# A change to a kernel

A Trainium2 kernel in raw Bass. Each change is traced through the code before it is run; then its result is given, and at the end why.

## The inputs

From the reference program:

~~~python
kernel_name = 'mk_gnn_preln_d2_gnn_r8_3ab9ff'
~~~

The reference program's inputs, by name, type and shape:

~~~text
x: float32 [12500, 64]
src: int32 [400000]
dst: int32 [400000]
edge_attr_64: float32 [400000, 64]
edge_weight: float32 [400000]
L0_gnn_W: float32 [64, 64]
L0_gnn_b: float32 [64]
L1_gnn_global_attr: float32 [512, 64]
L1_gnn_W1: float32 [192, 64]
L1_gnn_b1: float32 [64]
L1_gnn_W2: float32 [64, 64]
L1_gnn_b2: float32 [64]
L1_gnn_W3: float32 [64, 64]
L1_gnn_b3: float32 [64]
L1_gnn_g1: float32 [64]
L1_gnn_bt1: float32 [64]
L1_gnn_g2: float32 [64]
L1_gnn_bt2: float32 [64]
L1_gnn_g3: float32 [64]
L1_gnn_bt3: float32 [64]
~~~

## The kernel

This version passes the check below. Parts that the changes do not touch are left out, as marked.

~~~python
import concourse.bass as bass
from concourse import mybir
from contextlib import ExitStack
N = 12500
E = 400000
D = 64
P = 128
B = -(-N // P)
LAST = N - (B - 1) * P
NPAD = B * P
W = D + 1
T = 25
TT = E // P
CS = TT // T
ST = 5
KS = T // ST
KB = ST * B
UB = 5
HU = 7
HV = 16
HT = 15
HP = -(-(TT + T) // HT) * HT
HG = 42 * HT
HS = -(-HP // HG)
HR = HU * HT
HC = HV * HT
TG = 13
CA = 77
EG = CA * P * TG
TA = 18
NT = (E - EG) // P
NB = NT // TA
SPAN = 7
KEY = SPAN * B
KH = KEY // 2
RA = TA * SPAN
BI = 5
NI = CS // UB - 2
XB = 2
TB = BI * TA
RB = max(CA, NB)
UNIT = 1024
UT = UNIT // P
NU = -(-E // UNIT)
NL = 35
LR = 7
PPC = 7
NP = 2 * NL * PPC + LR
PR = 7
ON_ACT = (1, 3, 5, 8, 10, 12)
LEAD = 3
AHEAD = PPC - 5
CW = -(-TG // 3)
BY_ACT = [n % (2 * PPC) in ON_ACT for n in range(2 * PPC + LEAD)]
MADE = [BY_ACT[0:n + 1].count(BY_ACT[n]) for n in range(2 * PPC + LEAD)]
A_BANK = [(0, 1, 2, 5, 7)[n % 5] for n in range(30)] + [0, 1, 2, 5, 0, 1]
A_PREV = [max([m for m in range(n) if A_BANK[m] == A_BANK[n]], default=None) for n in range(2 * TA)]
LAST_7 = max(n for n in range(2 * TA) if A_BANK[n] == 7)
P_BANK = [(2, 3, 5, 6, 7)[j % 5] for j in range(2 * PPC)]
P_BACK = [min(d for d in range(1, 2 * PPC + 1) if P_BANK[(j - d) % (2 * PPC)] == P_BANK[j]) for j in range(2 * PPC)]
NG = 7
GB = B // NG
GC = GB * D
GP = GB // 2
COLS = B // 2 * P
BAD = P - LAST
H0 = 4 * P
H1 = GC - H0
OUTSIDE = 16384.0
EPS = 1e-5
assert HU * HV >= B and HT % ST == 0
assert CS * T == TT and TT * P == E and EG + NB * TA * P == E and RA <= P and NB == BI * NI + 1 + XB and TB <= P and TA % 3 == 0
assert UB * (NI + 2) == CS and UB == BI and NP - LR + 2 >= NU + B - 1 and 2 * NL + 6 < CA
assert 2 * PPC % LR == 0 and 2 * PPC % PR == 0 and not BY_ACT[0] and CA % 2 == 1
def gnn_kernel(nc, x, src, dst, ea, ew, w0, b0, gattr, w1, b1, w2, b2, w3, b3, g1, bt1, g2, bt2, g3, bt3, out):
    f32, bf16, f16, i32 = mybir.dt.float32, mybir.dt.bfloat16, mybir.dt.float16, mybir.dt.int32
    ALU, ACT, AX = mybir.AluOpType, mybir.ActivationFunctionType, mybir.AxisListType
# ... lines 78 to 85 left out
    h_tab = nc.dram_tensor("h_tab", [NPAD, D], f32).ap()
    sorted_d = nc.dram_tensor("sorted_d", [NU * UNIT, W], f32).ap()
    units_v = sorted_d.rearrange("(r j) d -> r (j d)", j=UT)
    base_d = nc.dram_tensor("base_d", [RB, 2], f32).ap()
    basei_d = nc.dram_tensor("basei_d", [RB, 2], i32).ap()
    cnt_d = nc.dram_tensor("cnt_d", [1, NPAD], f32).ap()
    rec_d = nc.dram_tensor("rec_d", [1, NPAD], f32).ap()
    ctx = ExitStack()
    with ctx:
        def sb(name, shape, dt=f32):
            return ctx.enter_context(nc.sbuf_tensor(name, shape, dt))
        def sem(name):
            return ctx.enter_context(nc.semaphore(name))
        VT = sb("VT", [P, (B + 1) * P])
        AT = sb("AT", [P, (B + 1) * P])
        Hs = sb("Hs", [P, B * D])
        S1 = sb("S1", [P, HP // 2 + 1 + UB * T * W])
        A = VT[:, 0:B * RA]
        A_out = A.rearrange("p (h r) -> p h r", r=RA)
        X1 = Hs
        X2 = Hs
        DB = (HU + HV) * HG // 2
        dst_all = AT[0:CA, DB:DB + P * TG].bitcast(i32)
        dst_rest = AT[0:NB, DB + P * TG:DB + P * TG + P * TA].bitcast(i32)
        EB = HP // 2 + 1
# ... lines 111 to 115 left out
        LB = 2 * TG * D + TG * P
        ld = S1[:, LB:LB + LR * UT * W].rearrange("p (q t w) -> p q t w", q=LR, t=UT)
        PB = LB + LR * UT * W
# ... lines 119 to 122 left out
        cmask = AT[0:HR, 12230:12230 + HC]
        hots_u = [a[:, 0:HU * HG // 2].bitcast(bf16).rearrange("p (g k t) -> p g k t", k=HU, t=HT) for a in (VT, AT)]
        hots_v = [a[:, HU * HG // 2:DB].bitcast(bf16).rearrange("p (g k t) -> p g k t", k=HV, t=HT) for a in (VT, AT)]
        v_i = AT[:, DB:DB + TT].bitcast(i32)
        hi_i = VT[:, DB:DB + TT].bitcast(i32)
        v_b = VT[:, DB + TT:DB + TT + HP // 2 + 1].bitcast(bf16)[:, 0:HP]
        zrow = VT[0:NU * P - E // UT, 12100:12100 + UT * W]
        orow = VT[0:1, 11000:11000 + (B + 1) * ST]
        c1 = VT[0:B, 0:NP]
        c2 = VT[0:B, 1000:1000 + NP]
        Rl = AT[:, 0:COLS]
        sq_s = AT[:, COLS:2 * COLS]
        o_rows = VT[:, 0:NG * GC].rearrange("p (q n) -> p q n", q=NG)
        def pair_bufs(a):
            v = a.rearrange("p (k q n) -> p k q n", k=4, q=2)
            return v[:, 0], v[:, 1], v[:, 2], v[:, 3]
        hg1, xc1, sq1, hT1 = pair_bufs(VT[:, 3200:3200 + 8 * GC])
        hg2, xc2, sq2, hT2 = pair_bufs(S1[:, 0:8 * GC])
        csum = sb("csum", [HR, HV * ST])
        sel_u = sb("sel_u", [HR, HU])
# ... lines 143 to 151 left out
        O = sb("O", [P, KS, KB], f16)
# ... lines 153 to 168 left out
        ident = sb("ident", [P, P])
        fold = sb("fold", [P, P])
        before = sb("before", [P, P])
# ... lines 172 to 229 left out
        ct_i = S1[:, EB + 3300:EB + 3300 + HC].bitcast(i32)
        cmul = VT[0:HR, DB + 1000:DB + 1000 + HC]
        Wd = sb("Wd", [P, 5, P])
        Wo = sb("Wo", [D, P])
        w1c = sb("w1c", [D, P])
# ... lines 235 to 237 left out
        Ws = sb("Ws", [P, P])
        ln_s = sb("ln_s", [P, GB])
        ln_m = sb("ln_m", [P, GB])
        ln_v = sb("ln_v", [P, 2, GB])
        ln_r = sb("ln_r", [P, 2, GB])
        ln_q = sb("ln_q", [P, GB])
        eps_t = sb("eps_t", [P, 1])
        st = sb("st", [P, 16])
        bias = sb("bias", [P, 3])
        sums = sb("sums", [P, 16])
        PS = ctx.enter_context(nc.psum_tensor("PS", [P, 8 * 512], f32))
        def bank(n, width, parts_n=P):
            return PS[0:parts_n, n * 512:n * 512 + width]
        A_ps = [bank(n, KH) for n in A_BANK]
        rank_ps = [bank(4, KB), bank(7, KB)]
        MT_ps = [PS[n * D:(n + 1) * D, 5 * 512:5 * 512 + RA] for n in range(2)]
        MT_all = bank(5, RA)
        small_ps = PS[:, 3 * 512 + 448:3 * 512 + 464]
        M_ps = PS[0:RA, 3 * 512 + 128:3 * 512 + 192]
        aT_ps = bank(6, 5 * TB).rearrange("p (n t) -> p n t", t=TB)
        ab_ps = PS[0:RA, 6 * 512 + 5 * TB:6 * 512 + 5 * TB + BI]
        aw_ps = bank(3, P, D)
        iota_ps = bank(4, P)
        cnt_ps = bank(5, HC, HR)
        cntT_ps = bank(6, HU, HV * ST)
        ex_ps = bank(7, HV * ST, HU)
        tot_ps = PS[0:HU, 7 * 512 + 100:7 * 512 + 101]
        rb_ps = PS[0:HU, 7 * 512 + 102:7 * 512 + 103]
        row_ps = bank(4, (B + 1) * ST, 2)
        st_ps = PS[0:B, 6 * 512 + 20:6 * 512 + 22]
        cum_ps = PS[0:B, 6 * 512 + 16:6 * 512 + 17]
        beta_ps = bank(5, NP)
        dup_ps = bank(7, NP)
        win_ps = [bank(n, P) for n in (0, 1)]
        pair_ps = [bank(n, P, W) for n in P_BANK]
        f_ps = bank(7, P, D)
        T_ps = [PS[:, j * P:(j + 1) * P] for j in range(GP)]
        T_all = PS[:, 0:GC]
        V_ps = [PS[:, 1024 + j * P:1024 + (j + 1) * P] for j in range(GP)]
        V_all = PS[:, 1024:1024 + GC]
        Z_ps = [[bank(4, H0), bank(5, H1)], [bank(6, H0), bank(7, H1)]]
        E_ps = [[bank(5, H0), bank(6, H1)], [bank(2, H0), bank(3, H1)]]
        Y_ps = [PS[:, 0:GC], PS[:, 1024:1024 + GC]]
        s_in = sem("x_loaded")
        s_src = sem("src_loaded")
        s_w = sem("weights_loaded")
        s_da = sem("dst_loaded")
        s_zero = sem("zeros_ready")
        s_iota = sem("iotas_ready")
        s_const = sem("constants_ready")
        s_hi = sem("buckets_ready")
        s_hb = sem("buckets_narrowed")
        s_vb = sem("low_buckets_narrowed")
        s_hot = sem("digit_one_hots_ready")
        s_hp = sem("digit_one_hots_counted")
        s_cs2 = sem("streams_summed")
        s_ct = sem("digit_counts_product")
        s_ctT = sem("digit_counts_ready")
        s_ex = sem("row_prefixes_product")
        s_tu = sem("row_totals_ready")
# ... lines 298 to 364 left out
        s_ep = sem("edge_part_product")
        s_em = sem("edge_part_ready")
        s_na = sem("node_sums_added")
        s_a1 = sem("first_layer_activated")
        s_fok = sem("extra_buffers_free")
        s_fl = sem("extra_edges_loaded")
# ... lines 371 to 386 left out
        s_bp = sem("next_bias_product")
        s_wr = sem("next_weights_ready")
        s_b1 = sem("first_bias_ready")
        s_y = sem("normed_ready")
        s_yT = sem("normed_transposed")
        s_o = sem("out_rows_ready")
        s_out = [sem("out_stored_even"), sem("out_stored_odd")]
        cuts = [2 + (2 * UB - 2) * i // NG for i in range(NG + 1)]
        block = ctx.enter_context(nc.Block())
        @block.sync
        def _(sp):
            def load_rows(c, q):
                sp.dma_start(src_c[:, q, :], src_v[:, ds(c * T, T)]).then_inc(s_es[q], 16)
                sp.dma_start(es[:, q, :, 0:D],
                             ea_v[:, ds(c * T * D, T * D)].rearrange("p (t d) -> p t d", d=D)).then_inc(s_es[q], 16)
            def load_x(to):
                sp.dma_start(to[:, 0:(B - 1) * D].rearrange("p (b d) -> p b d", d=D),
                             x[0:(B - 1) * P, :].rearrange("(b p) d -> p b d", p=P)).then_inc(s_in, 16)
                sp.dma_start(to[0:LAST, (B - 1) * D:B * D], x[(B - 1) * P:N, :]).then_inc(s_in, 16)
            def load_batches(g, b, nb):
                sp.wait_ge(s_ak, g)
                for n in range(3):
                    a = tile_v[n][ds(b * TA, nb * TA), :]
                    sp.dma_start(arow_i[0:nb * TA, n, :], a.bitcast(i32) if n == 2 else a).then_inc(s_al, 16)
            def load_chunk(c, q):
                for to, a in zip((gsrc_i, gdst_i, gew), chunk_of):
                    sp.dma_start(to[:, q, 0:TG], a[ds(c * P, P), :]).then_inc(s_gm[q], 16)
            def refill(c, q, rounds):
                sp.wait_ge(s_sc[q], 16 * T * rounds)
                load_rows(c, q)
            sp.dma_start(src_i, src_v).then_inc(s_src, 16)
            sp.wait_ge(s_zero, 1)
            sp.dma_start(units_v[E // UT:NU * P, :], zrow).then_inc(s_da, 16)
            load_x(X1)
            for n, w in enumerate((w0, w1[0:D, :], w1[D:2 * D, :], w2, w3)):
                for o in (0, D):
                    sp.dma_start(Wd[o:o + D, n, o:o + D], w).then_inc(s_w, 16)
            sp.dma_start(Wo[:, D:P], w1[D:2 * D, :]).then_inc(s_w, 16)
            with nc.allow_non_contiguous_dma(reason="columns of 64 values"):
                for n, v in enumerate((b1, b2, b3, g1, g2, g3, bt1, bt2, bt3)):
                    for o in (0, D):
                        sp.dma_start(vecs[o:o + D, n:n + 1], v.rearrange("(d o) -> d o", o=1)).then_inc(s_w, 16)
                sp.dma_start(gcol[:, :], gattr[0:1, :].rearrange("o d -> d o")).then_inc(s_w, 16)
            for o in (0, D):
                sp.dma_start(w1c[:, o:o + D], w1[2 * D:3 * D, :]).then_inc(s_w, 16)
            sp.dma_start(brow[:, :], b0.rearrange("(o d) -> o d", o=1).broadcast_to([P, D])).then_inc(s_w, 16)
            load_chunk(0, 0)
            load_chunk(1, 1)
            for n in range(3):
                a = tile_v[n][0:TA, :]
                sp.dma_start(arow_i[0:TA, n, :], a.bitcast(i32) if n == 2 else a).then_inc(s_al, 16)
            sp.wait_ge(s_vb, 1)
            sp.wait_ge(s_const, 1)
# ... lines 440 to 444 left out
            for i in range(NG):
                if 0 < i <= UB:
                    refill(UB + i - 1, i - 1, 1)
                sp.wait_ge(s_Hs, i + 2)
                sp.dma_start(hv[:, i * GB:(i + 1) * GB, :],
                             Hs[:, i * GC:(i + 1) * GC].rearrange("p (b d) -> p b d", d=D)).then_inc(s_Ho[i % 2], 16)
                if i == 1:
                    sp.wait_ge(s_bs, 1)
# ... lines 453 to 469 left out
            def load_unit(p, q):
                r = sp.value_load(tau_i[0:1, ds(p, 1)], min_val=0, max_val=(NU - 1) * P)
                sp.dma_start(ld[:, q, :, :].rearrange("p t w -> p (t w)"), units_v[ds(r, P), :]).then_inc(s_ld[q], 16)
            def next_unit(p, q):
                sp.wait_ge(s_pp, p - LR + 1)
                load_unit(p, q)
            def next_chunk(c, q):
                sp.wait_ge(s_wp, c + 1)
                load_chunk(c, q)
            for p in range(LR):
                load_unit(p, p)
            with sp.Fori(0, NL) as i:
                for j in range(2 * PPC):
                    if j % PPC == AHEAD + 1:
                        next_chunk(2 * i + 2 + j // PPC, j // PPC)
                    next_unit(2 * PPC * i + LR + j, j % LR)
            for c in range(2 * NL + 2, CA):
                next_chunk(c, c % 2)
                if c == 2 * NL + 2:
                    sp.wait_ge(s_vt, 1)
                    sp.dma_start(cnt_d, VT[D:W, 0:NPAD]).then_inc(s_cs, 16)
                    sp.wait_ge(s_cs, 16)
                    sp.dma_start(cnt_s[:, :], cnt_d.rearrange("o (p f) -> (o p) f", p=P)).then_inc(s_cl, 16)
                    sp.wait_ge(s_rc, 1)
                    sp.dma_start(rec_d.rearrange("o (p f) -> (o p) f", p=P), cnt_s[:, :]).then_inc(s_rs, 16)
                    sp.wait_ge(s_rs, 16)
                    with nc.allow_non_contiguous_dma(reason="one row for 64 partitions"):
                        for q in range(2):
                            sp.dma_start(Hs[q * D:(q + 1) * D, :].rearrange("p (j n) -> p j n", n=P),
                                         rec_d.rearrange("o (j q n) -> o q j n", q=2, n=P)[:, q].broadcast_to([D, B // 2, P])).then_inc(s_rl, 16)
            sp.wait_ge(s_zero, 2)
            load_x(X2)
            sp.wait_ge(s_wa, CA + 2)
            extra = sp.value_load(nf_i[0:1, 0:1], min_val=0, max_val=CS)
            with sp.If(extra > 0), sp.Fori(0, extra) as i:
                sp.wait_ge(s_fok, i + 1)
                for to, a in zip((gsrc_i, gdst_i, gew), all_v):
                    sp.dma_start(to[:, 0, :], a[ds(i * P, P), :]).then_inc(s_fl, 16)
            o_v = out[0:(B - 1) * P, :].rearrange("(b p) d -> p b d", p=P)
            for i in range(NG):
                sp.wait_ge(s_o, i + 1)
                rows = o_rows[:, i, :].rearrange("p (b d) -> p b d", d=D)
                nb = GB if i < NG - 1 else GB - 1
                sp.dma_start(o_v[:, i * GB:i * GB + nb, :], rows[:, 0:nb, :]).then_inc(s_out[i % 2], 16)
            sp.dma_start(out[(B - 1) * P:N, :], o_rows[0:LAST, NG - 1, GC - D:GC]).then_inc(s_out[(NG - 1) % 2], 16)
            sp.wait_ge(s_out[0], 16 * 5)
            sp.wait_ge(s_out[1], 16 * 3)
        @block.gpsimd
        def _(pool):
# ... lines 519 to 529 left out
            g.iota(slot_i, pattern=[[0, TA], [1, SPAN]], base=0, channel_multiplier=0).then_inc(s_iota, 1)
            def scatter(c, q, by_step=False):
                if not by_step:
                    pool.wait_ge(s_pos, c + 1)
                pool.wait_ge(s_col, c + 1)
                pool.sem_inc(s_pace, 1)
                for t in range(T):
                    if by_step and t % ST == 0:
                        pool.wait_ge(s_p0, t // ST + 1)
                    pool.indirect_dma_start(
                        out=sorted_d, out_offset=bass.IndirectOffsetOnAxis(ap=sidx[:, q, t:t + 1], axis=0),
                        in_=es[:, q, t, :], in_offset=None).then_inc(s_sc[q], 16)
            def gather(c, q, rounds):
                pool.wait_ge(s_gm[q], 48 * rounds)
                pool.wait_ge(s_wp, c + 1)
                pool.sem_inc(s_pace, 1)
                for t in range(TG):
                    pool.indirect_dma_start(
                        out=gat[:, q, t * D:(t + 1) * D], out_offset=None, in_=h_tab,
                        in_offset=bass.IndirectOffsetOnAxis(ap=gsrc_i[:, q, t:t + 1], axis=0)).then_inc(s_g[q], 16)
# ... lines 550 to 558 left out
            pool.wait_ge(s_Ho[1], 16 * 3)
            with pool.Fori(0, CA // 2) as i:
                gather(2 * i, 0, i + 1)
                gather(2 * i + 1, 1, i + 1)
            gather(CA - 1, 0, CA // 2 + 1)
            pool.wait_ge(s_wa, CA + 2)
            extra = pool.value_load(nf_i[0:1, 0:1], min_val=0, max_val=CS)
            with pool.If(extra > 0), pool.Fori(0, extra) as i:
# ... lines 567 to 573 left out
        def _(act):
            def column(c, q, rounds):
                act.wait_ge(s_es[q], 32 * rounds)
                nc.scalar.activation(es[:, q, :, D], src_c[:, q, :], ACT.Identity, bias=ones[:, 0:1]).then_inc(s_col, 1)
            def square(n, xc, sq):
                act.wait_ge(s_xc, n + 1)
                nc.scalar.activation(sq, xc, ACT.Square).then_inc(s_sq, 1)
            def deviation(n, q):
                act.wait_ge(s_var, n + 1)
                nc.scalar.activation(ln_r[:, q, :], ln_v[:, q, :], ACT.Sqrt, bias=eps_t[:, :], scale=1.0 / D).then_inc(s_std, 1)
            def transposed_h(n, hT):
                act.wait_ge(s_hTp, n + 1)
                nc.scalar.copy(hT, T_all).then_inc(s_hTs, 1)
            def next_starts(m):
                act.wait_ge(s_R, m + 1)
                nc.scalar.copy(starts_r[:, :], rank_ps[KS % 2]).then_inc(s_nx, 1)
# ... lines 590 to 610 left out
            def tile_weights(b, k):
                for h in range(2):
                    act.wait_ge(s_ap, 2 * (TA * b + k) + h + 5)
                    nc.scalar.copy(A_out[:, h * (B // 2):(h + 1) * (B // 2), k * SPAN:(k + 1) * SPAN],
                                   A_ps[2 * k + h].rearrange("p (h d) -> p h d", d=SPAN)).then_inc(s_ke, 1)
            def batch_rows(b):
                act.wait_ge(s_Hd, b + 1)
                nc.scalar.copy(MT_sb[:, :], MT_all).then_inc(s_MT, 1)
            def batch_columns(b):
                act.wait_ge(s_Mp, b + 1)
                nc.scalar.copy(M_sb[0:RA, :], M_ps).then_inc(s_Ms, 1)
            def tiles(b, before):
                batch_rows(before)
                for k in range(TA):
                    tile_weights(b, k)
                    if k == 2:
                        batch_columns(before)
# ... lines 628 to 638 left out
            def pair(p, j, rounds):
                q = j % LR
                act.wait_ge(s_ld[q], 16 * rounds)
                nc.scalar.activation(nprel[:, MADE[j] % 2, :], ld[:, q, :, D], ACT.Identity, bias=bases2[:, ds(p, 1)], scale=-1.0)
                nc.scalar.drain()
                act.wait_ge(s_pa, p)
                for t in range(UT):
                    nc.scalar.activation(poh[j % PR][:, t * P:(t + 1) * P], iota_f[:, :], ACT.Abs,
                                         bias=nprel[:, MADE[j] % 2, t:t + 1])
                nc.scalar.drain()
                nc.scalar.activation(poh[j % PR], poh[j % PR], ACT.Relu, bias=ones[:, 0:1],
                                     scale=-1.0).then_inc(s_oha, 1)
            act.wait_ge(s_pt, 1)
            for j in range(LEAD):
                if BY_ACT[j]:
                    pair(j, j, 1)
            with act.Fori(0, NL) as i:
                for j in range(2 * PPC):
                    if BY_ACT[j + LEAD]:
                        pair(2 * PPC * i + j + LEAD, j + LEAD, 2 * PPC // LR * i + (j + LEAD) // LR + 1)
            act.wait_ge(s_b1, 1)
            def activate(to, z, n, col):
                return nc.scalar.activation(to, z, ACT.Relu, bias=bias[:, n:n + 1], accum_out=sums[:, col:col + 1])
            def activate_last(to, z, n, col):
                nc.scalar.activation(to[:, 0:H1 - BAD], z[:, 0:H1 - BAD], ACT.Relu, bias=bias[:, n:n + 1],
                                     accum_out=sums[:, col:col + 1])
                return nc.scalar.activation(to[0:D, H1 - BAD:H1], z[0:D, H1 - BAD:H1], ACT.Relu, bias=bias[0:D, n:n + 1],
                                            accum_out=sums[0:D, 15:16])
            def first_layer(i):
                for h in range(2):
                    act.wait_ge(s_z, 2 * i + h + 1)
                    (activate if 2 * i + h + 1 < 2 * NG else activate_last)(
                        Rl[:, i * GC + h * H0:i * GC + H0 + h * H1], Z_ps[0][h], 0, 2 * i + h).then_inc(s_a1, 1)
            square(NG, xc2[:, 0, :], sq2[:, 0, :])
            for i in range(NG):
                if i + 1 < NG:
                    q = (i + 1) % 2
                    square(NG + i + 1, xc2[:, q, :], sq2[:, q, :])
                deviation(NG + i, i % 2)
                if i:
                    first_layer(i - 1)
                transposed_h(NG + i, hT2[:, 0, :])
            first_layer(NG - 1)
            for n in range(3):
                if n:
                    act.wait_ge(s_wr, n)
                    for i in range(NG):
                        for h in range(2):
                            act.wait_ge(s_z, 2 * NG * n + 2 * i + h + 1)
                            (activate if 2 * i + h + 1 < 2 * NG else activate_last)(
                                Rl[:, i * GC + h * H0:i * GC + H0 + h * H1], Z_ps[i % 2][h], n, 2 * i + h).then_inc(s_r, 1)
                act.wait_ge(s_mean, n + 1)
                nc.scalar.activation(sq_s[:, 0:COLS - BAD], Rl[:, 0:COLS - BAD], ACT.Square, bias=st[:, 2:3],
                                     accum_out=st[:, 3:4])
                nc.scalar.activation(sq_s[0:D, COLS - BAD:COLS], Rl[0:D, COLS - BAD:COLS], ACT.Square,
                                     bias=st[0:D, 2:3], accum_out=st[0:D, 4:5]).then_inc(s_dev, 1)
                act.wait_ge(s_vs, n + 1)
                nc.scalar.activation(st[:, 7:8], st[:, 6:7], ACT.Sqrt, bias=eps_t[:, :], scale=1.0 / N).then_inc(s_sd, 1)
            act.wait_ge(s_bn, 3)
            for i in range(NG):
                if i >= 2:
                    act.wait_ge(s_yT, i - 1)
                nc.scalar.activation(hg2[:, i % 2, :], Rl[:, i * GC:(i + 1) * GC], ACT.Identity, bias=st[:, 11:12],
                                     scale=st[:, 9:10]).then_inc(s_y, 1)
        @block.vector
        def _(dve):
            V = nc.vector
            def fence():
                V.drain()
            def by_block(a):
                return a.rearrange("p (b d) -> p b d", d=D)
            V.memset(X1[:, (B - 1) * D:B * D], 0.0)
            V.memset(zrow, 0.0)
            V.memset(Wd[:, :, :], 0.0)
            V.memset(Wo[:, :], 0.0)
            V.memset(st[:, :], 0.0)
# ... lines 715 to 734 left out
            def constants():
# ... lines 736 to 748 left out
                V.tensor_copy(pmod_f[:, :], pmod_i[:, :])
                V.tensor_scalar(ident[:, :], iota_f[:, :], pid_f[:, :], None, ALU.is_equal)
                V.tensor_scalar(before[:, :], iota_f[:, :], pid_f[:, :], None, ALU.is_gt)
                V.tensor_scalar(before_h[:, :], iota_f[:, :], pid_f[:, :], None, ALU.is_gt)
# ... lines 753 to 756 left out
            def constants_used_from_counting():
                V.tensor_copy(pick[:, :, :], ident[0:HU, 0:HU].unsqueeze(2).broadcast_to([HU, HU, 2]))
                V.tensor_tensor(rt_f, rt_f, slot_m[:, 0:HR].unsqueeze(1).broadcast_to([P, 2, HR]), ALU.mult)
                fence()
# ... lines 761 to 780 left out
            def one_hots(m):
                for k in range(KS):
                    V.tensor_tensor(O[:, k, :].rearrange("p (b s) -> p b s", s=ST),
                                    iota_r[:, :].rearrange("p (b s) -> p b s", s=ST),
                                    hi_b[:, ds(m * T + k * ST, ST)].unsqueeze(1).broadcast_to([P, B, ST]),
                                    ALU.is_equal).then_inc(s_O, 1)
            def ranks(m, q, n, freed=None, by_step=False, evicted=None):
                dve.wait_ge(s_L, m + 1)
                if evicted is not None:
# ... lines 790 to 884 left out
            def mean_and_centre(xg, xc):
                V.tensor_reduce(ln_s[:, :], by_block(xg), AX.X, ALU.add)
                fence()
                V.tensor_scalar(ln_m[:, :], ln_s[:, :], 1.0 / D, None, ALU.mult)
                fence()
                V.tensor_tensor(by_block(xc), by_block(xg), ln_m[:, :].unsqueeze(2).broadcast_to([P, GB, D]),
                                ALU.subtract).then_inc(s_xc, 1)
            def normalise(n, q, xc, sq, hg):
                dve.wait_ge(s_sq, n + 1)
                V.tensor_reduce(ln_v[:, q, :], by_block(sq), AX.X, ALU.add).then_inc(s_var, 1)
                scale(n, q, xc, hg)
            def scale(n, q, xc, hg):
                dve.wait_ge(s_std, n + 1)
                V.reciprocal(ln_q[:, :], ln_r[:, q, :])
                fence()
                V.scalar_tensor_tensor(out=by_block(hg), in0=by_block(xc), scalar=0.0,
                                       in1=ln_q[:, :].unsqueeze(2).broadcast_to([P, GB, D]),
                                       op0=ALU.max, op1=ALU.mult).then_inc(s_h, 1)
            def table_rows(i):
                dve.wait_ge(s_Hp, i + 1)
                V.tensor_tensor(by_block(Hs[:, i * GC:(i + 1) * GC]), by_block(V_all),
                                brow[:, :].unsqueeze(1).broadcast_to([P, GB, D]), ALU.add).then_inc(s_Hs, 1)
            dve.wait_ge(s_in, 32)
            dve.wait_ge(s_w, 16 * 33)
            mean_and_centre(X1[:, 0:GC], xc1[:, 0, :])
# ... lines 910 to 992 left out
            def columns(g, b, nb):
                dve.wait_ge(s_at, g + 1)
                V.tensor_copy(acol[:, :].rearrange("p (n t) -> p n t", t=TB)[:, :, 0:nb * TA], aT_ps[:, 0:2, 0:nb * TA])
                V.tensor_scalar(rown[0:RA, 0:nb], ab_ps[:, 0:nb], slot_of[0:RA, :], None, ALU.add)
                fence()
                V.tensor_tensor(rown[0:RA, 0:nb], rown[0:RA, 0:nb],
                                bases[0:RA, :].rearrange("p (c f) -> p f c", f=2)[:, 1, ds(b, nb)], ALU.subtract)
                fence()
            def add_batch(b):
                to = dve.value_load(bases_i[0:1, ds(2 * b + 1, 1)], min_val=0, max_val=N - 1)
                dve.wait_ge(s_aw, b + 1)
                a = AT[0:D, ds(to, P)]
                V.tensor_tensor(a, a, aw_ps, ALU.add)
# ... lines 1006 to 1036 left out
            dve.wait_ge(s_Hd, NB)
            V.memset(VT[0:W, :], 0.0)
            V.tensor_copy(iota_ps, iota_i[:, :])
            fence()
            def chunk_places(c, q, rounds):
                dve.wait_ge(s_gm[q], 48 * rounds)
                V.tensor_copy(drel[:, 0:TG], gdst_i[:, q, 0:TG])
                fence()
                V.tensor_scalar(drel[:, 0:TG], drel[:, 0:TG], bases[:, ds(2 * c, 1)], outs[:, :], ALU.subtract, ALU.add)
                fence()
                dve.wait_ge(s_wp, c + 2)
            def chunk_weights(q, t0, t1):
                for t in range(t0, t1):
                    last = V.tensor_scalar(S_oh[:, t * P:(t + 1) * P], iota_f[:, :], drel[:, t:t + 1], gew[:, q, t:t + 1],
                                           ALU.is_equal, ALU.mult)
                return last
            def chunk(c, q, rounds):
                chunk_places(c, q, rounds)
                chunk_weights(q, 0, TG).then_inc(s_S, 1)
            def chunk_place(c):
                return dve.value_load(bases_i[0:1, ds(2 * c, 1)], min_val=0, max_val=N - 1)
            def add_chunk(c, q, to):
                dve.wait_ge(s_wp, c + 3)
                a = AT[0:D, ds(to, P)]
                V.tensor_tensor(a, a, win_ps[q][0:D, :], ALU.add)
                fence()
                V.tensor_tensor(a, a, win_ps[q][D:P, :], ALU.add).then_inc(s_wa, 1)
            def pair(p, j, rounds):
                q = j % LR
                dve.wait_ge(s_ld[q], 16 * rounds)
                V.tensor_scalar(prel[:, MADE[j] % 2, :], ld[:, q, :, D], bases2[:, ds(p, 1)], None, ALU.subtract)
                fence()
                V.tensor_tensor(poh[j % PR].rearrange("p (t i) -> p t i", i=P),
                                iota_ps.unsqueeze(1).broadcast_to([P, UT, P]),
                                prel[:, MADE[j] % 2, :].unsqueeze(2).broadcast_to([P, UT, P]), ALU.is_equal).then_inc(s_oh, 1)
            def pair_place(p):
                return dve.value_load(beta_i[0:1, ds(p, 1)], min_val=0, max_val=NPAD)
            def add_pair(p, j, to):
                dve.wait_ge(s_pp, p + 1)
                a = VT[0:W, ds(to, P)]
                V.tensor_tensor(a, a, pair_ps[j % (2 * PPC)], ALU.add).then_inc(s_pa, 1)
            for q in range(UB):
# ... lines 1079 to 1082 left out
            chunk(0, 0, 1)
            with dve.Fori(0, NL) as i:
                p0 = 2 * PPC * i
                to = pair_place(p0)
                for j in range(2 * PPC):
                    if j % PPC == AHEAD + 1:
                        window_to = chunk_place(2 * i + j // PPC)
                    if not BY_ACT[j + LEAD]:
                        pair(p0 + j + LEAD, j + LEAD, 2 * PPC // LR * i + (j + LEAD) // LR + 1)
                    pair_to = to
                    if j + 1 < 2 * PPC:
                        to = pair_place(p0 + j + 1)
                    if BY_ACT[j + LEAD]:
                        fence()
# ... lines 1097 to 1112 left out
            V.drain().then_inc(s_vt, 1)
            def edge_part(i):
                for h in range(2):
                    dve.wait_ge(s_ep, 2 * i + h + 1)
                    V.tensor_tensor(VT[:, 2 * i * GC + h * H0:2 * i * GC + H0 + h * H1], E_ps[i % 2][h],
                                    Hs[:, i * GC + h * H0:i * GC + H0 + h * H1], ALU.mult).then_inc(s_em, 1)
            for c in range(2 * NL + 1, CA):
                add_chunk(c - 1, (c - 1) % 2, chunk_place(c - 1))
                chunk(c, c % 2, c // 2 + 1)
                if c == 2 * NL + 1:
                    dve.wait_ge(s_cl, 16)
                    V.tensor_tensor(cnt_s[:, :], cnt_s[:, :], node_f[:, :], ALU.max)
                    fence()
                    V.reciprocal(cnt_s[:, :], cnt_s[:, :])
                    fence()
                    V.tensor_tensor(cnt_s[:, :], cnt_s[:, :], node_f[:, :], ALU.mult).then_inc(s_rc, 1)
                if c == 2 * NL + 3:
                    dve.wait_ge(s_rl, 32)
                    for i in range(2):
                        edge_part(i)
                if c == 2 * NL + 4:
                    for i in range(2, NG):
                        edge_part(i)
                    fence()
                    V.memset(X2[:, (B - 1) * D:B * D], 0.0)
                    V.drain().then_inc(s_zero, 1)
            add_chunk(CA - 1, 0, chunk_place(CA - 1))
            fence()
            extra = dve.value_load(nf_i[0:1, 0:1], min_val=0, max_val=CS)
            with dve.If(extra > 0), dve.Fori(0, extra) as i:
                dve.wait_ge(s_fl, 48 * i + 48)
                dve.wait_ge(s_fd, 16 * T * i + 16 * T)
                rows = xgat.rearrange("p (t d) -> p t d", d=D)
                V.tensor_tensor(rows, rows, gew[:, 0, :].unsqueeze(2).broadcast_to([P, T, D]), ALU.mult)
                V.tensor_copy(drel[:, :], gdst_i[:, 0, :])
                fence()
                with dve.Fori(0, B) as j:
                    dve.wait_ge(s_fm, i * B + j + 1)
                    V.tensor_tensor(Sx.rearrange("p (t i) -> p t i", i=P), iota_f[:, :].unsqueeze(1).broadcast_to([P, T, P]),
                                    drel[:, :].unsqueeze(2).broadcast_to([P, T, P]), ALU.is_equal).then_inc(s_fs, 1)
                    dve.wait_ge(s_fm, i * B + j + 2)
                    V.tensor_scalar(drel[:, :], drel[:, :], float(P), None, ALU.subtract)
                    a = AT[0:D, ds(j * P, P)]
                    V.tensor_tensor(a, a, f_ps, ALU.add)
                    fence()
                V.drain().then_inc(s_fok, 1)
            V.drain().then_inc(s_rest, 1)
            dve.wait_ge(s_in, 64)
            def centre(i):
                xg = X2[:, i * GC:(i + 1) * GC]
                dve.wait_ge(s_at2, i + 1)
                V.tensor_tensor(xg, xg, V_all, ALU.add).then_inc(s_na, 1)
                fence()
                mean_and_centre(xg, xc2[:, i % 2, :])
            centre(0)
            for i in range(NG):
                q = i % 2
                if i + 1 < NG:
                    centre(i + 1)
                dve.wait_ge(s_sq, NG + i + 1)
                V.tensor_reduce(ln_v[:, q, :], by_block(sq2[:, q, :]), AX.X, ALU.add).then_inc(s_var, 1)
                if i >= 2:
                    dve.wait_ge(s_hTp, NG + i - 1)
                scale(NG + i, q, xc2[:, q, :], hg2[:, q, :])
            for n in range(3):
                if n:
                    dve.wait_ge(s_r, 2 * NG * n)
                else:
                    dve.wait_ge(s_a1, 2 * NG)
                V.tensor_reduce(st[:, 0:1], sums[:, :], AX.X, ALU.add).then_inc(s_sum, 1)
                dve.wait_ge(s_tot, n + 1)
# ... lines 1184 to 1197 left out
                if n < 2:
                    V.tensor_scalar(Ws[:, :], Wd[:, 3 + n, :], st[:, 9:10], None, ALU.mult)
                    dve.wait_ge(s_bp, n + 1)
                    V.tensor_tensor(bias[:, n + 1:n + 2], small_ps[:, 4:5], vecs[:, n + 1:n + 2], ALU.add).then_inc(s_wr, 1)
            for i in range(NG):
                dve.wait_ge(s_yT, i + 1)
                V.tensor_tensor(o_rows[:, i, :], X2[:, i * GC:(i + 1) * GC], Y_ps[i % 2], ALU.add).then_inc(s_o, 1)
        @block.tensor
        def _(pe):
            mm = nc.tensor.matmul
            def transpose_h(hg):
                for j in range(GP):
                    last = nc.tensor.transpose(T_ps[j], hg[:, j * P:(j + 1) * P], ident[:, :])
                return last
            def table_product(i):
                pe.wait_ge(s_h, i + 1)
                transpose_h(hg1[:, i % 2, :]).then_inc(s_hTp, 1)
                pe.wait_ge(s_hTs, i + 1)
                pe.wait_ge(s_Hs, i + 1)
                for j in range(GP):
                    last = mm(V_ps[j], hT1[:, 0, j * P:(j + 1) * P], Wd[:, 0, :], start=True, stop=True)
                last.then_inc(s_Hp, 1)
            def starts_product(m, first=False):
                pe.wait_ge(s_O, KS * m + KS)
                if first:
                    mm(rank_ps[0], ones[0:1, :], starts_r[0:1, :], start=True, stop=False)
                else:
                    pe.wait_ge(s_X, m)
                    pe.wait_ge(s_nx, m)
                    mm(rank_ps[0], last_row[:, :], starts_r[:, :], start=True, stop=False)
                for k in range(KS):
                    last = mm(rank_ps[0], before_h[:, :], O[:, k, :], start=False, stop=(k == KS - 1))
                last.then_inc(s_L, 1)
            for i in range(HS):
# ... lines 1232 to 1239 left out
            pe.wait_ge(s_cs2, 1)
            mm(cntT_ps, csum[:, :], sel_u[:, :], start=True, stop=True).then_inc(s_ct, 1)
            pe.wait_ge(s_ctT, 1)
            mm(ex_ps, cntT[:, :], before[0:HV * ST, 0:HV * ST], start=True, stop=True)
            mm(tot_ps, cntT[:, :], ones[0:HV * ST, 0:1], start=True, stop=True).then_inc(s_ex, 1)
            pe.wait_ge(s_tu, 1)
            mm(rb_ps, before[0:HU, 0:HU], tot_u[:, 0:1], start=True, stop=True).then_inc(s_rb, 1)
            pe.wait_ge(s_ou, 1)
            for u in range(HU):
                w = min(HV * ST, (B + 1) * ST - u * HV * ST)
                last = mm(row_ps[:, u * HV * ST:u * HV * ST + w], pick[:, u, :], off_u[:, 0:w], start=True, stop=True)
            last.then_inc(s_ob, 1)
            pe.wait_ge(s_dig, 1)
            starts_product(0, first=True)
            for m in range(2):
                starts_product(m + 1)
# ... lines 1256 to 1260 left out
            pe.wait_ge(s_nr, 1)
            mm(st_ps[:, 0:1], orow[:, :].rearrange("p (b s) -> p b s", s=ST)[:, 0:B, 0], ones[0:1, 0:1], start=True, stop=True)
            mm(st_ps[:, 1:2], nrow[:, :], ones[0:1, 0:1], start=True, stop=True).then_inc(s_st, 1)
            pe.wait_ge(s_cn, 1)
            mm(cum_ps, before[0:B, 0:B], stf[:, 3:4], start=True, stop=True).then_inc(s_cu, 1)
            pe.wait_ge(s_cc, 1)
            mm(beta_ps, ones[0:B, :], c1, start=True, stop=True)
            mm(dup_ps, ones[0:B, :], c2, start=True, stop=True).then_inc(s_bp2, 1)
            pe.wait_ge(s_nw, 1)
            mm(small_ps[:, 6:7], ones[:, :], badf[:, 3:4], start=True, stop=True)
            mm(small_ps[:, 1:2], w1c[:, :], gcol[:, :], start=True, stop=True).then_inc(s_cum, 1)
            def transposed(g, nb):
                nt = nb * TA
                pe.wait_ge(s_ak, g + 1)
                mm(ab_ps[:, 0:nb], tile_of[0:nt, :], abatch[0:nt, 0:nb], start=True, stop=True)
                for n in range(5):
                    last = nc.tensor.transpose(aT_ps[:, n, 0:nt], arow[0:nt, n, :], ident[0:nt, 0:nt])
                last.then_inc(s_at, 1)
            def batch_columns(b):
                pe.wait_ge(s_MT, b + 1)
                mm(M_ps, MT_sb[:, :], fold[:, 0:D], start=True, stop=True).then_inc(s_Mp, 1)
            def batch_sum(b):
                pe.wait_ge(s_ro, b + 1)
                pe.wait_ge(s_Ms, b + 1)
                mm(aw_ps, M_sb[0:RA, :], roh[0:RA, :], start=True, stop=True).then_inc(s_aw, 1)
            def tiles(b, ranked, before=None, chunk=None):
                for k in range(TA):
# ... lines 1288 to 1306 left out
            def batch_rows(b, h0, h1):
                if h0 == 0:
                    pe.wait_ge(s_ke, 2 * TA * b + 2 * TA + 3)
                for h in range(h0, h1):
                    last = mm(MT_ps[h % 2], Hs[:, h * D:(h + 1) * D], A[:, h * RA:(h + 1) * RA], start=(h < 2), stop=(h >= B - 2))
                if h1 == B:
                    last.then_inc(s_Hd, 1)
# ... lines 1314 to 1331 left out
            def window(c, q, rounds):
                pe.wait_ge(s_S, c + 1)
                pe.wait_ge(s_g[q], 16 * TG * rounds)
                pe.wait_ge(s_wa, c + 1)
                for t in range(TG):
                    half = slice(t % 2 * D, t % 2 * D + D)
                    last = mm(win_ps[q][half, :], gat[:, q, t * D:(t + 1) * D], S_oh[:, t * P:(t + 1) * P],
                              start=(t < 2), stop=(t >= TG - 2))
                last.then_inc(s_wp, 1)
            def pair(p, j, made):
                pe.wait_ge(s_oha if BY_ACT[j] else s_oh, made)
                pe.wait_ge(s_pa, p + 6 - P_BACK[j % (2 * PPC)])
                for t in range(UT):
                    last = mm(pair_ps[j % (2 * PPC)], ld[:, j % LR, t, :], poh[j % PR][:, t * P:(t + 1) * P],
                              start=(t == 0), stop=(t == UT - 1))
                last.then_inc(s_pp, 1)
            pair(0, 0, 1)
            with pe.Fori(0, NL) as i:
                for j in range(2 * PPC):
                    pair(2 * PPC * i + j + 1, j + 1, BY_ACT[0:2 * PPC].count(BY_ACT[j + 1]) * i + MADE[j + 1])
                    if j % PPC == AHEAD - 1:
                        window(2 * i + j // PPC, j // PPC, i + 1)
            pair(2 * PPC * NL + 1, 1, BY_ACT[0:2 * PPC].count(BY_ACT[1]) * NL + MADE[1])
            def edge_part(i):
                ve = VT[0:D, i * GB * P:(i + 1) * GB * P].rearrange("p (j q n) -> p j q n", q=2, n=P)
                for h, (j0, j1) in enumerate(((0, H0 // P), (H0 // P, GP))):
                    if i >= 2:
                        pe.wait_ge(s_em, 2 * i + h - 3)
                    z = E_ps[i % 2][h].rearrange("p (j n) -> p j n", n=P)
                    mm(z, Wd[0:D, 2, :], ve[:, j0:j1, 0, :], start=True, stop=False)
                    mm(z, Wo[:, :], ve[:, j0:j1, 1, :], start=False, stop=True).then_inc(s_ep, 1)
            for c in range(2 * NL, CA):
                window(c, c % 2, c // 2 + 1)
                if c == 2 * NL + 2:
                    pe.wait_ge(s_vt, 1)
                    for i in range(2):
                        edge_part(i)
                if c == 2 * NL + 3:
                    for i in range(2, NG):
                        edge_part(i)
            extra = pe.value_load(nf_i[0:1, 0:1], min_val=0, max_val=CS)
            with pe.If(extra > 0), pe.Fori(0, extra) as i:
                with pe.Fori(0, B) as j:
                    pe.wait_ge(s_fs, i * B + j + 1)
                    for t in range(T):
                        last = mm(f_ps, xgat[:, t * D:(t + 1) * D], Sx[:, t * P:(t + 1) * P], start=(t == 0), stop=(t == T - 1))
                    last.then_inc(s_fm, 1)
            pe.wait_ge(s_rest, 1)
            def node_sums(i):
                for b in range(GB):
                    last = nc.tensor.transpose(V_all[:, b * D:(b + 1) * D], AT[0:D, (i * GB + b) * P:(i * GB + b + 1) * P],
                                               ident[0:D, 0:D])
                last.then_inc(s_at2, 1)
            def first_layer(i):
                pe.wait_ge(s_h, NG + i + 1)
                transpose_h(hg2[:, i % 2, :]).then_inc(s_hTp, 1)
                pe.wait_ge(s_hTs, NG + i + 1)
                for h in range(2):
                    if i:
                        pe.wait_ge(s_a1, 2 * i + h - 1)
                    mm(Z_ps[0][h], Wd[:, 1, :], hT2[:, 0, h * H0:H0 + h * H1], start=True, stop=False)
                    mm(Z_ps[0][h], ident[:, :], VT[:, 2 * i * GC + h * H0:2 * i * GC + H0 + h * H1],
                       start=False, stop=True).then_inc(s_z, 1)
            node_sums(0)
            pe.wait_ge(s_na, 1)
            node_sums(1)
            for i in range(NG):
                if i + 2 < NG:
                    pe.wait_ge(s_na, i + 2)
                    node_sums(i + 2)
                first_layer(i)
            for n in range(3):
                if n:
                    pe.wait_ge(s_wr, n)
                    for i in range(NG):
                        for h in range(2):
                            if i >= 2:
                                pe.wait_ge(s_r, 2 * NG * (n - 1) + 2 * i + h - 3)
                            mm(Z_ps[i % 2][h], Ws[:, :], Rl[:, i * GC + h * H0:i * GC + H0 + h * H1], start=True, stop=True).then_inc(s_z, 1)
                pe.wait_ge(s_sum, n + 1)
                mm(small_ps[:, 2:3], fold[:, :], st[:, 0:1], start=True, stop=True).then_inc(s_tot, 1)
                pe.wait_ge(s_vp, n + 1)
                mm(small_ps[:, 3:4], fold[:, :], st[:, 5:6], start=True, stop=True).then_inc(s_vtot, 1)
                if n < 2:
                    pe.wait_ge(s_bn, n + 1)
                    mm(small_ps[:, 4:5], Wd[:, 3 + n, :], st[:, 11:12], start=True, stop=True).then_inc(s_bp, 1)
            for i in range(NG):
                pe.wait_ge(s_y, i + 1)
                if i >= 2:
                    pe.wait_ge(s_o, i - 1)
                for j in range(GP):
                    last = nc.tensor.transpose(Y_ps[i % 2][:, j * P:(j + 1) * P], hg2[:, i % 2, j * P:(j + 1) * P], ident[:, :])
                last.then_inc(s_yT, 1)
_INS = ["x", "src", "dst", "edge_attr_64", "edge_weight", "L0_gnn_W", "L0_gnn_b", "L1_gnn_global_attr",
        "L1_gnn_W1", "L1_gnn_b1", "L1_gnn_W2", "L1_gnn_b2", "L1_gnn_W3", "L1_gnn_b3",
        "L1_gnn_g1", "L1_gnn_bt1", "L1_gnn_g2", "L1_gnn_bt2", "L1_gnn_g3", "L1_gnn_bt3"]
def kernel(**inputs):
    import numpy as np
    import concourse.bacc as bacc
    from concourse.bass_utils import run_bass_kernel_spmd
    nc = bacc.Bacc("TRN2", target_bir_lowering=False, num_devices=1)
    arrays, args = {}, []
    for name in _INS:
        a = np.ascontiguousarray(inputs[name])
        arrays[f"in_{name}"] = a
        args.append(nc.dram_tensor(f"in_{name}", a.shape, mybir.dt.from_np(a.dtype), kind="ExternalInput").ap())
    out = nc.dram_tensor("out_0", (N, D), mybir.dt.float32, kind="ExternalOutput").ap()
# ... lines 1439 to 1442 left out
~~~

## The check

Each version is built for the chip and then run in the instruction-level simulator with its race detector on. The run must end, and the outputs must be finite and agree with the reference within bounds. A version can fail by a data race, a semaphore race, a deadlock, NaN or inf, wrong values, a read of memory that it has not written, or a refusal by the build. The simulator fills memory that was never written with NaN and refuses most reads of bytes that still belong to an earlier tile.

## Change 1, to the kernel above

~~~diff
--- before.py
+++ after.py
@@ -59,6 +59,8 @@
 P_BANK = [(2, 3, 5, 6, 7)[j % 5] for j in range(2 * PPC)]
 P_BACK = [min(d for d in range(1, 2 * PPC + 1) if P_BANK[(j - d) % (2 * PPC)] == P_BANK[j]) for j in range(2 * PPC)]
 NG = 7
+EDGE_CHUNK = [2 * NL + 2 + i // 2 for i in range(NG)]
+XG = 4
 GB = B // NG
 GC = GB * D
 GP = GB // 2
@@ -279,6 +281,7 @@
         E_ps = [[bank(5, H0), bank(6, H1)], [bank(2, H0), bank(3, H1)]]
         Y_ps = [PS[:, 0:GC], PS[:, 1024:1024 + GC]]
         s_in = sem("x_loaded")
+        s_x2 = sem("x_of_first_groups_reloaded")
         s_src = sem("src_loaded")
         s_w = sem("weights_loaded")
         s_da = sem("dst_loaded")
@@ -399,9 +402,10 @@
                 sp.dma_start(src_c[:, q, :], src_v[:, ds(c * T, T)]).then_inc(s_es[q], 16)
                 sp.dma_start(es[:, q, :, 0:D],
                              ea_v[:, ds(c * T * D, T * D)].rearrange("p (t d) -> p t d", d=D)).then_inc(s_es[q], 16)
-            def load_x(to):
-                sp.dma_start(to[:, 0:(B - 1) * D].rearrange("p (b d) -> p b d", d=D),
-                             x[0:(B - 1) * P, :].rearrange("(b p) d -> p b d", p=P)).then_inc(s_in, 16)
+            def load_x(to, b0, b1, signal):
+                sp.dma_start(to[:, b0 * D:b1 * D].rearrange("p (b d) -> p b d", d=D),
+                             x[b0 * P:b1 * P, :].rearrange("(b p) d -> p b d", p=P)).then_inc(signal, 16)
+            def load_last_x(to):
                 sp.dma_start(to[0:LAST, (B - 1) * D:B * D], x[(B - 1) * P:N, :]).then_inc(s_in, 16)
             def load_batches(g, b, nb):
                 sp.wait_ge(s_ak, g)
@@ -417,7 +421,8 @@
             sp.dma_start(src_i, src_v).then_inc(s_src, 16)
             sp.wait_ge(s_zero, 1)
             sp.dma_start(units_v[E // UT:NU * P, :], zrow).then_inc(s_da, 16)
-            load_x(X1)
+            load_x(X1, 0, B - 1, s_in)
+            load_last_x(X1)
             for n, w in enumerate((w0, w1[0:D, :], w1[D:2 * D, :], w2, w3)):
                 for o in (0, D):
                     sp.dma_start(Wd[o:o + D, n, o:o + D], w).then_inc(s_w, 16)
@@ -497,8 +502,11 @@
                         for q in range(2):
                             sp.dma_start(Hs[q * D:(q + 1) * D, :].rearrange("p (j n) -> p j n", n=P),
                                          rec_d.rearrange("o (j q n) -> o q j n", q=2, n=P)[:, q].broadcast_to([D, B // 2, P])).then_inc(s_rl, 16)
+            sp.wait_ge(s_em, 2 * XG)
+            load_x(X2, 0, XG * GB, s_x2)
             sp.wait_ge(s_zero, 2)
-            load_x(X2)
+            load_x(X2, XG * GB, B - 1, s_in)
+            load_last_x(X2)
             sp.wait_ge(s_wa, CA + 2)
             extra = sp.value_load(nf_i[0:1, 0:1], min_val=0, max_val=CS)
             with sp.If(extra > 0), sp.Fori(0, extra) as i:
@@ -668,7 +676,7 @@
                 for h in range(2):
                     act.wait_ge(s_z, 2 * i + h + 1)
                     (activate if 2 * i + h + 1 < 2 * NG else activate_last)(
-                        Rl[:, i * GC + h * H0:i * GC + H0 + h * H1], Z_ps[0][h], 0, 2 * i + h).then_inc(s_a1, 1)
+                        Rl[:, i * GC + h * H0:i * GC + H0 + h * H1], Z_ps[i % 2][h], 0, 2 * i + h).then_inc(s_a1, 1)
             square(NG, xc2[:, 0, :], sq2[:, 0, :])
             for i in range(NG):
                 if i + 1 < NG:
@@ -1128,11 +1136,10 @@
                     V.tensor_tensor(cnt_s[:, :], cnt_s[:, :], node_f[:, :], ALU.mult).then_inc(s_rc, 1)
                 if c == 2 * NL + 3:
                     dve.wait_ge(s_rl, 32)
-                    for i in range(2):
+                for i in range(NG):
+                    if EDGE_CHUNK[i] == c - 1:
                         edge_part(i)
-                if c == 2 * NL + 4:
-                    for i in range(2, NG):
-                        edge_part(i)
+                if EDGE_CHUNK[NG - 1] == c - 1:
                     fence()
                     V.memset(X2[:, (B - 1) * D:B * D], 0.0)
                     V.drain().then_inc(s_zero, 1)
@@ -1157,8 +1164,11 @@
                     fence()
                 V.drain().then_inc(s_fok, 1)
             V.drain().then_inc(s_rest, 1)
-            dve.wait_ge(s_in, 64)
             def centre(i):
+                if i == 0:
+                    dve.wait_ge(s_x2, 16)
+                if i == XG:
+                    dve.wait_ge(s_in, 64)
                 xg = X2[:, i * GC:(i + 1) * GC]
                 dve.wait_ge(s_at2, i + 1)
                 V.tensor_tensor(xg, xg, V_all, ALU.add).then_inc(s_na, 1)
@@ -1352,6 +1362,9 @@
                     if j % PPC == AHEAD - 1:
                         window(2 * i + j // PPC, j // PPC, i + 1)
             pair(2 * PPC * NL + 1, 1, BY_ACT[0:2 * PPC].count(BY_ACT[1]) * NL + MADE[1])
+            def busy_product(n):
+                for _ in range(n):
+                    mm(bank(4, 512), ident[:, :], Wd.rearrange("p n m -> p (n m)")[:, 0:512], start=True, stop=True)
             def edge_part(i):
                 ve = VT[0:D, i * GB * P:(i + 1) * GB * P].rearrange("p (j q n) -> p j q n", q=2, n=P)
                 for h, (j0, j1) in enumerate(((0, H0 // P), (H0 // P, GP))):
@@ -1364,11 +1377,11 @@
                 window(c, c % 2, c // 2 + 1)
                 if c == 2 * NL + 2:
                     pe.wait_ge(s_vt, 1)
-                    for i in range(2):
+                for i in range(NG):
+                    if EDGE_CHUNK[i] == c:
                         edge_part(i)
-                if c == 2 * NL + 3:
-                    for i in range(2, NG):
-                        edge_part(i)
+                if c < CA - 1:
+                    busy_product(6)
             extra = pe.value_load(nf_i[0:1, 0:1], min_val=0, max_val=CS)
             with pe.If(extra > 0), pe.Fori(0, extra) as i:
                 with pe.Fori(0, B) as j:
@@ -1383,14 +1396,16 @@
                                                ident[0:D, 0:D])
                 last.then_inc(s_at2, 1)
             def first_layer(i):
+                for h in range(2):
+                    if i >= 2:
+                        pe.wait_ge(s_a1, 2 * i + h - 3)
+                    mm(Z_ps[i % 2][h], ident[:, :], VT[:, 2 * i * GC + h * H0:2 * i * GC + H0 + h * H1],
+                       start=True, stop=False)
                 pe.wait_ge(s_h, NG + i + 1)
                 transpose_h(hg2[:, i % 2, :]).then_inc(s_hTp, 1)
                 pe.wait_ge(s_hTs, NG + i + 1)
                 for h in range(2):
-                    if i:
-                        pe.wait_ge(s_a1, 2 * i + h - 1)
-                    mm(Z_ps[0][h], Wd[:, 1, :], hT2[:, 0, h * H0:H0 + h * H1], start=True, stop=False)
-                    mm(Z_ps[0][h], ident[:, :], VT[:, 2 * i * GC + h * H0:2 * i * GC + H0 + h * H1],
+                    mm(Z_ps[i % 2][h], Wd[:, 1, :], hT2[:, 0, h * H0:H0 + h * H1],
                        start=False, stop=True).then_inc(s_z, 1)
             node_sums(0)
             pe.wait_ge(s_na, 1)
~~~

### Trace

**Step 1. The hunks in order.**
- New constants: `EDGE_CHUNK` and `XG = 4`. With NL = 35, `EDGE_CHUNK` = [72, 72, 73, 73, 74, 74, 75].
- New semaphore `s_x2`.
- `load_x` is split into a ranged load and `load_last_x`. The X1 call keeps its range and signal.
- The X2 load becomes two: blocks 0..55 after `s_em` >= 8 on `s_x2`, and blocks 56..96 plus the last block after `s_zero` >= 2 on `s_in`.
- ACT's `first_layer` reads `Z_ps[i % 2]` (banks 4,5 or 6,7).
- DVE and PE edge parts are spread over chunks by `EDGE_CHUNK`.
- `centre` waits on `s_x2` at i = 0 and on `s_in` at i = 4.
- `busy_product(6)` writes bank 4 on PE after windows 70..75.
- PE's `first_layer` puts the VT product first and alternates `Z_ps`.

**Step 2. Sizes.** B = 98, GB = 14, GC = 896, H0 = 512, H1 = 384, CA = 77. `XG * GB` = 56, so the first X2 load fills Hs columns 0..3583. The second fills 3584..6207. The last block fills 6208..6271 on 84 partitions. All 6272 columns are covered, and the memset covers the other partitions of the last block.

**Step 3. Do the PE and DVE edge parts still match?** PE makes parts 0,1 after window 72, parts 2,3 after 73, 4,5 after 74 and 6 after 75. DVE takes them one chunk later, at c = 73, 74, 75, 76. `range(2 * NL + 1, CA)` reaches 76, so part 6 and the memset are emitted. `s_zero` gets its second increment.

**Step 4. Can the two queues wait in a circle?** PE part 2 waits `s_em` >= 1, raised by DVE part 0 at c = 73. Before that DVE needs window 72, chunk 73 and `s_rl`, none of which needs PE part 2. PE part 4 waits `s_em` >= 5, from DVE part 2 at c = 74, which needs window 73. PE issued that window before part 2. PE part 6 waits 9 and 10, from DVE part 4 at c = 75, which needs window 74, issued earlier. Window 76 needs chunk 76, which needs window 75, issued before PE part 6. No cycle appears.

**Step 5. Does the SP close one?** `sp.wait_ge(s_em, 2 * XG)` comes after `next_chunk(76)`, which waits `s_wp` >= 77, window 74. All chunk loads are issued by then. DVE reaches `s_em` = 8 at c = 74 with nothing further from SP. The order is sound.

**Step 6. Is Hs free for the early load?** Part i reads Hs columns 896i..896i+895. Eight increments mean parts 0..3 complete, so columns below 3584 are read. Later parts read from 3584 up. The reciprocal DMA into Hs was awaited by `dve.wait_ge(s_rl, 32)` before any `s_em`, so the two DMA writes are ordered too. The second load follows `V.drain().then_inc(s_zero, 1)`, after part 6.

**Step 7. Does every X2 reader wait?** `centre(0)` waits `s_x2` >= 16, one DMA's full count, and groups 0..3 lie in that load. `centre(4)` waits `s_in` >= 64: 32 from X1, then 16 + 16. X1's 32 was awaited long before, so no other increment can meet this wait. The final `o_rows` additions are on the same engine later.

**Step 8. Edge parts in PSUM and VT.** Parts use banks 5,6 and 2,3. Windows use 0 and 1. DVE's h = 0 write covers VT offsets 0..511, while PE's h = 1 read covers 1024..1791 of the same group. The h = 1 write, 512..895, lies in what h = 0 read. Spreading the parts does not move these.

**Step 9. `busy_product` operands.** `ident` and 512 of the 640 fp32 columns of Wd go to one 2 KiB bank, which is the limit for one matmul. Wd is zeroed, then loaded under `s_w`; DVE waited `16 * 33` before PE's first `s_h`-gated use. The result is never read. `Wd.rearrange` is called without a slice; whether the handle offers it is not shown.

**Step 10. Who else touches bank 4?** `iota_ps` = bank 4 is read by each DVE `pair`. The first busy product follows window 70. The last DVE pair is at i = 34, j = 13: j + LEAD = 16, 16 % 14 = 2, not in `ON_ACT`, so DVE reads bank 4 for pair 492. Is that before the PE write? PE's pair 491 waits `s_pa` >= 491 + 6 - 4 = 493. With the offset of 5 that the formula implies, this is only add 487, from j = 11, and does not close it.

**Step 11. The other wait.** Window 70 waits `s_S` >= 71, chunk 70's one-hots. Those are built inside the loop in thirds (`CW`), after slot `j % PPC == AHEAD + 1`, that is j = 10. The exact slots are in left-out lines 1097 to 1112. `AHEAD = PPC - 5` leaves four slots, 10 to 13, fitting one add and three thirds. With the last third at j = 13, its increment stands behind pair 492 in the DVE queue, which the Trainium skill (its TensorE page) calls strict FIFO. This closes if so; were the last third at j = 12, the read would be unordered with the PE write. For products after window 72, `s_vt` orders everything.

**Step 12. `first_layer` on PE.** The first VT product now precedes `s_h`, but `pe.wait_ge(s_rest, 1)` already covers all DVE edge parts and any `f_ps` read of bank 7. Z groups stay open in two separate banks while transposes write banks 0 and 1. The skill's PSUM page says `first_mm` clears bits only in the bank it touches, so the sums survive.

**Step 13. Reuse of Z.** At i = 2, h = 0 the wait is `s_a1` >= 1, ACT's read of group 0 half 0. At i = 6, h = 1 it is 10, group 4 half 1. ACT runs `first_layer(i-2)` in its iteration i-1, before `transposed_h(i-1)`, so no cycle. ACT reads `Z_ps[i % 2]`, the same pair.

**Step 14. hT2, AT and the next layer.** `s_z` now sits on the hT2 product, the last reader. ACT's `first_layer(i-1)` waits for it before `transposed_h(i)` overwrites hT2. Rl group i is written after `s_z`, hence after `node_sums(i+2)`; later node sums read from column 1792(i+3), beyond Rl group i. Layer 2 starts after `s_wr`, which follows all 14 `s_a1`.

**Step 15. Weighing.** X2, edge and Z accesses are all closed by printed waits. The riskiest access is the bank 4 write after window 70, closed by `pe.wait_ge(s_S, c + 1)` if the last third sits in slot 13 as the constants suggest. The forecast is a pass, with a PSUM race as the remaining doubt.

Verdict before the run: it passes the check (chance of passing: 82 in 100).

### Result

The version passed the check.

## Why change 1 passed

A near version failed with a semaphore race:

~~~text
SemaphoreRace: DVE (I-6840) waits for semaphore $100 x_loaded >= 48, which can be met by SP (I-756) (incremented it to 48) and also by SP (I-759) (incremented it to 80): on hardware the wait may pass after either.
~~~

From that version to this one:

~~~diff
--- before.py
+++ after.py
@@ -282,4 +282,5 @@
         Y_ps = [PS[:, 0:GC], PS[:, 1024:1024 + GC]]
         s_in = sem("x_loaded")
+        s_x2 = sem("x_of_first_groups_reloaded")
         s_src = sem("src_loaded")
         s_w = sem("weights_loaded")
@@ -402,7 +403,7 @@
                 sp.dma_start(es[:, q, :, 0:D],
                              ea_v[:, ds(c * T * D, T * D)].rearrange("p (t d) -> p t d", d=D)).then_inc(s_es[q], 16)
-            def load_x(to, b0, b1):
+            def load_x(to, b0, b1, signal):
                 sp.dma_start(to[:, b0 * D:b1 * D].rearrange("p (b d) -> p b d", d=D),
-                             x[b0 * P:b1 * P, :].rearrange("(b p) d -> p b d", p=P)).then_inc(s_in, 16)
+                             x[b0 * P:b1 * P, :].rearrange("(b p) d -> p b d", p=P)).then_inc(signal, 16)
             def load_last_x(to):
                 sp.dma_start(to[0:LAST, (B - 1) * D:B * D], x[(B - 1) * P:N, :]).then_inc(s_in, 16)
@@ -421,5 +422,5 @@
             sp.wait_ge(s_zero, 1)
             sp.dma_start(units_v[E // UT:NU * P, :], zrow).then_inc(s_da, 16)
-            load_x(X1, 0, B - 1)
+            load_x(X1, 0, B - 1, s_in)
             load_last_x(X1)
             for n, w in enumerate((w0, w1[0:D, :], w1[D:2 * D, :], w2, w3)):
@@ -503,7 +504,7 @@
                                          rec_d.rearrange("o (j q n) -> o q j n", q=2, n=P)[:, q].broadcast_to([D, B // 2, P])).then_inc(s_rl, 16)
             sp.wait_ge(s_em, 2 * XG)
-            load_x(X2, 0, XG * GB)
+            load_x(X2, 0, XG * GB, s_x2)
             sp.wait_ge(s_zero, 2)
-            load_x(X2, XG * GB, B - 1)
+            load_x(X2, XG * GB, B - 1, s_in)
             load_last_x(X2)
             sp.wait_ge(s_wa, CA + 2)
@@ -1165,6 +1166,8 @@
             V.drain().then_inc(s_rest, 1)
             def centre(i):
-                if i in (0, XG):
-                    dve.wait_ge(s_in, 48 if i == 0 else 80)
+                if i == 0:
+                    dve.wait_ge(s_x2, 16)
+                if i == XG:
+                    dve.wait_ge(s_in, 64)
                 xg = X2[:, i * GC:(i + 1) * GC]
                 dve.wait_ge(s_at2, i + 1)
~~~

The split reload of X2 was the easiest place to break. The first load, of columns 0 to 3583, starts after `sp.wait_ge(s_em, 2 * XG)`. The other two start after `sp.wait_ge(s_zero, 2)`, which does not wait for the first to land, so all three can be in flight.

In the near version all three raised `s_in` from 32. `centre(0)` then waited for 48, and the message says SP (I-756) could meet that by reaching 48 and SP (I-759) by reaching 80. The wait therefore did not identify the first load, and group 0 could be added over bytes not yet landed. The Trainium skill's DMA page gives the same hazard: two DMAs in flight on one semaphore can fill each other's count.

Here `load_x(X2, 0, XG * GB, s_x2)` is the only increment of `s_x2`, so `dve.wait_ge(s_x2, 16)` needs that load's full count. `s_in` keeps 32 from X1 and 16 + 16 from the later loads. `dve.wait_ge(s_in, 64)` at `i == XG` is the whole total and can be met only when both have landed. The deciding rule, one wait per identifiable set of increments, is in the message and that page.

The trace in hindsight. The forecast was right. Step 7 decided it: `s_x2` gets a single DMA's 16, and 64 is the whole of `s_in`. It did not discuss the shared-semaphore alternative that the near version shows. Step 11 rested on left-out lines for the slot of the last third, and step 10 inferred the offset of 5 in `s_pa`. Step 15 named the bank 4 write as the riskiest access, which the near version's message does not touch. The simulator's pass settles, for its own race detector, the doubt on bank 4 and, for the build, the doubt on `Wd.rearrange`. Neither the slot itself nor the behaviour on a chip is settled by it.

To carry over. When one DMA load is split so that a consumer starts after the first piece, check that every increment the early wait does not count is ordered after that wait or after the increments it counts: pieces in flight together on one semaphore, with no such order, make a threshold that counts only some of them ambiguous.
